# RWKV time/channel mix, multi-head attention and gated mixture of experts, fp32

A Trainium2 kernel in raw Bass, and a series of changes to it. Each change is traced through the code, then its result is given.

The kernel runs a software pipeline over the batch elements: a turn has 32 slots, and in it one element is at the head stage, one in the RWKV tail, one in the attention core and one in the expert stage. Each engine's `turn` walks the slots and calls the steps that its `HEAD`, `TAIL`, `POST` and, except on the vector engine, `CORE` tables key to a slot or half slot. The PSUM bank `psA` is shared by 28 uses per turn in the order of `USES`; PE raises `a_full` after each write and the reader raises `a_taken`. Scores go through `psS` to the maxima and through `psT` to the exponentials, and `psT` also carries the experts' hidden products, while `psY` collects one expert's output in four token chunks. All ordering across engines is by hand-written semaphore counts.

## The inputs

The reference program's inputs, by name, type and shape:

~~~text
L0_attn_x: float32 [8, 512, 128]
L0_attn_ln0_g: float32 [128]
L0_attn_ln0_b: float32 [128]
L0_attn_ln1_g: float32 [128]
L0_attn_ln1_b: float32 [128]
L0_attn_time_decay: float32 [128]
L0_attn_time_first: float32 [128]
L0_attn_tm_k: float32 [128]
L0_attn_tm_v: float32 [128]
L0_attn_tm_r: float32 [128]
L0_attn_Wk: float32 [128, 128]
L0_attn_Wv: float32 [128, 128]
L0_attn_Wr: float32 [128, 128]
L0_attn_Wo: float32 [128, 128]
L0_attn_cm_k: float32 [128]
L0_attn_cm_r: float32 [128]
L0_attn_Wck: float32 [128, 512]
L0_attn_Wcv: float32 [512, 128]
L0_attn_Wcr: float32 [128, 128]
L0_ffn_ln1_g: float32 [128]
L0_ffn_ln1_b: float32 [128]
L0_ffn_ln2_g: float32 [128]
L0_ffn_ln2_b: float32 [128]
L0_ffn_Wq: float32 [128, 128]
L0_ffn_Wk: float32 [128, 128]
L0_ffn_Wv: float32 [128, 128]
L0_ffn_Wo: float32 [128, 128]
L0_ffn_Wg: float32 [128, 8]
L0_ffn_W1: float32 [8, 128, 512]
L0_ffn_b1: float32 [8, 512]
L0_ffn_W2: float32 [8, 512, 128]
L0_ffn_b2: float32 [8, 128]
~~~

## The kernel

This version passes the check below. Parts that the changes do not touch are left out, as marked.

~~~python
from contextlib import ExitStack
import concourse.bass as bass
from concourse import mybir
F32 = mybir.dt.float32
F32R = mybir.dt.float32r
U32 = mybir.dt.uint32
ALU = mybir.AluOpType
ACT = mybir.ActivationFunctionType
AX_X = mybir.AxisListType.X
P = 128
EPS = 1e-5
VEC = ["L0_attn_ln0_g", "L0_attn_ln0_b", "L0_attn_ln1_g", "L0_attn_ln1_b", "L0_attn_time_decay",
       "L0_attn_time_first", "L0_attn_tm_k", "L0_attn_tm_v", "L0_attn_tm_r", "L0_attn_cm_k",
       "L0_attn_cm_r", "L0_ffn_ln1_g", "L0_ffn_ln1_b", "L0_ffn_ln2_g", "L0_ffn_ln2_b"]
SQUARE = ["L0_attn_Wk", "L0_attn_Wv", "L0_attn_Wr", "L0_attn_Wo", "L0_attn_Wcr",
          "L0_ffn_Wq", "L0_ffn_Wk", "L0_ffn_Wv", "L0_ffn_Wo"]
class Signal:
    def __init__(self, handle, per, start):
        self.sem, self.per, self.start = handle, per, start
    def at(self, b, k):
        return b * self.per + (k + self.start)
    def due(self, b, k):
        return not isinstance(b, int) or self.at(b, k) > self.start
class Chain:
    def __init__(self, engine, handle, per):
        self.engine, self.sem, self.per = engine, handle, per
    def begin(self, b, k=0):
        self.b, self.k = b, k
    def step(self, instruction):
        self.k += 1
        instruction.then_inc(self.sem, 1)
    def wait(self):
        self.engine.wait_ge(self.sem, self.b * self.per + self.k)
    def link(self, instruction):
        self.step(instruction)
        self.wait()
    def end(self):
        assert self.k == self.per, (self.sem, self.k, self.per)
def build(nc, t, out):
    x = t["L0_attn_x"]
    B, T, C = x.shape
    NT = T // P
    F = t["L0_attn_Wck"].shape[1]
    NF = F // P
    E = t["L0_ffn_Wg"].shape[1]
    H, DH = 16, C // 16
    G = 4
    NG = H // G
    HW = P // G
    RS = 3 * DH
    RM = RS + 2
    SCALE = float(DH) ** -0.5
    NEG = -1e38
    assert C == P and T == 512 and E == 8 and NF == 4
    with ExitStack() as ctx:
        def sb(name, shape, dt=F32):
            return ctx.enter_context(nc.sbuf_tensor(name, shape, dt))
        def bank(name, shape):
            return ctx.enter_context(nc.psum_tensor(name, shape, F32))
        def sig(name, per=1, start=0):
            return Signal(ctx.enter_context(nc.semaphore(name)), per, start)
        def sem(name):
            return ctx.enter_context(nc.semaphore(name))
# ... lines 64 to 71 left out
        NV = len(VEC)
# ... lines 73 to 84 left out
        X = sb("X", [P, NT, C])
        Z0 = sb("Z0", [P, NT, C])
        ZA = sb("ZA", [P, NT, C])
        XA = sb("XA", [P, T + 1])
        D = sb("D", [P, T])
        MK = sb("MK", [P, T])
        MV = sb("MV", [P, T])
        MR = sb("MR", [P, T])
        K = sb("K", [P, T])
        V = sb("V", [P, T])
        R = sb("R", [P, T])
        PP = sb("PP", [P, T + 1])
        EE = sb("EE", [P, 4, T])
        EV = sb("EV", [P, T])
        AA = sb("AA", [P, T + 1])
        BB = sb("BB", [P, T + 1])
        N2 = K
        D1 = D
        DD = EV
        N1 = EV
        GT = MV
        Y1 = sb("Y1", [P, NT, C])
        KK = EE
        RT = Z0
        X1 = sb("X1", [P, NT, C])
        Z1 = sb("Z1", [P, NT, C])
        HT = sb("HT", [P, T])
        QA = sb("QA", [P, NT, H, HW])
        KA = sb("KA", [P, NT, H, HW])
        VA = sb("VA", [P, NT, H, HW])
        KT = sb("KT", [P, NG, T], F32R)
# ... lines 116 to 122 left out
        NM = sb("NM", [P, NT, H])
        Q2 = sb("Q2", [P, 2, T], F32R)
        PT = sb("PT", [P, 2 * G, T])
        CT = sb("CT", [P, T])
        RD = sb("RD", [P, NT, G])
        CX = sb("CX", [P, NT, H, DH])
        Z1b = sb("Z1b", [P, NT, C])
        CXT = sb("CXT", [P, T])
        Y3 = sb("Y3", [P, NT, C])
        XZ = sb("XZ", [P, NT, C])
        RES = sb("RES", [P, NT, C])
        ZM = sb("ZM", [P, NT, C])
        MT = sb("MT", [P, T])
        MH = sb("MH", [P, T], F32R)
        ML = sb("ML", [P, T], F32R)
# ... lines 138 to 142 left out
        EX = sb("EX", [P, NT, E])
        PR = sb("PR", [P, NT, E])
        M8 = sb("M8", [P, NT, 8])
        I8 = sb("I8", [P, NT, 8], U32)
        IF = sb("IF", [P, NT, 2])
# ... lines 148 to 151 left out
        WT = sb("WT", [P, NT, E])
        WTT = CXT[0:E, :]
# ... lines 154 to 158 left out
        psY = bank("psY", [P, T])
        s_vec = sem("s_vec")
        s_sq = sem("s_sq")
        s_w1 = sem("s_w1")
        s_w2 = sem("s_w2")
        s_ident = sem("s_ident")
        s_const = sem("s_const")
        s_colT = sem("s_colT")
        s_cols = sem("s_cols")
        s_dec = sem("s_dec")
        s_wrow = sem("s_wrow")
        s_w1s = sem("s_w1s")
        USES = ["kt2", "qt2", "kt3", "qt3", "q2_1", "wo", "xc", "kk0", "kk1", "q2_2", "kk2", "kk3", "rr", "kv", "zh", "k",
                "kt0", "q2_3", "q", "ZA", "qt0", "K", "V", "R", "kt1", "qt1", "q2_0", "v"]
        def turns_late(u):
            return -1 if u.isupper() else int(u in ("q2_1", "q2_2", "q2_3", "kt2", "qt2", "kt3", "qt3"))
        def use(b, name):
            late, at = turns_late(name), USES.index(name)
            if not isinstance(b, int):
                before = use(3, name) - 3 * len(USES)
                return b * len(USES) + before
            own = b + late
            return sum(0 <= n - turns_late(u) < B and (n < own or i < at)
                       for n in range(-1, own + 1) for i, u in enumerate(USES))
        a_full = sem("a_full")
        a_taken = sem("a_taken")
# ... lines 185 to 209 left out
        NS = NG * NT * G
# ... lines 211 to 215 left out
        v_full = sig("v_full", NG * NT)
        c_full = sig("c_full", NG)
        ct_ready = sig("ct_ready", NG)
        cx_ready = sig("cx_ready", NG)
        kept = sig("kept")
        X_CTX, X_OUT, X_ROWS, X_LOGITS, X_GATE, X_BIAS = range(6)
        x_full = sig("x_full", 6)
        x_taken = sig("x_taken", 6)
        h_full = sig("h_full", E * NF)
        h_taken = sig("h_taken", E * NF, start=1)
        y_full = sig("y_full", E, start=1)
        y_taken = sig("y_taken", E, start=1)
        SCORES = (0, 4, 4, 4, 4, 0, 0, 0)
        def score_tiles(k):
            return range(sum(SCORES[:k]), sum(SCORES[:k + 1]))
        def expert_chunk(s):
            return divmod((s - 6) % SLOTS, NT)
        c_stats = sig("c_stats")
        c_rstd = sig("c_rstd")
        zm_ready = sig("zm_ready")
        ml_ready = sig("ml_ready")
        ex_ready = sig("ex_ready")
        wt_ready = sig("wt_ready")
        out_done = sig("out_done", 16, start=16)
        dve_h, dve_a, dve_c = sem("dve_h"), sem("dve_a"), sem("dve_c")
        dve_m, dve_x = sem("dve_m"), sem("dve_x")
        pool_h, pool_a, pool_c = sem("pool_h"), sem("pool_a"), sem("pool_c")
        def chunk(ap, c):
            return ap[:, c * P:(c + 1) * P]
        def heads(ap):
            return ap.rearrange("p (c h d) -> p c h d", h=H, d=DH)
        def tokens(ap):
            return ap.rearrange("p (c n) -> p c n", c=NT)
# ... lines 249 to 256 left out
        SLOTS, PER = 8 * NG, 8
        FIRST, FIRST_HEAD = 6, 20
        def roles(tail, head, core, post, first=FIRST):
            for s in range(first, SLOTS):
                yield s, tail, head, core, post, None
            for s in range(FIRST):
                yield s, head, None, tail, core, post
# ... lines 264 to 272 left out
        def extras(s, *parts):
            for b, table in parts:
                if b is not None:
                    for step in table.get(s, ()):
                        step(b)
# ... lines 278 to 284 left out
            def load(b):
                if x_used.due(b, 0):
                    sp.wait_ge(x_used.sem, x_used.at(b, 0))
                sp.dma_start(X[:, :, :], x[b].rearrange("(c p) n -> p c n", p=P)).then_inc(x_in.sem, 16)
            def store(b):
                sp.wait_ge(y_taken.sem, y_taken.at(b, E))
                sp.dma_start(out[b].rearrange("(c p) n -> p c n", p=P), RES[:, :, :]).then_inc(out_done.sem, 16)
# ... lines 292 to 310 left out
        N_VEC, N_SQ, N_CONST = 16 * (NV + 1), 16 * (len(SQUARE) + 4), 10 + E
        @block.gpsimd
        def _(pool):
# ... lines 314 to 347 left out
            def shift(b, u):
                pool.wait_ge(a_taken, use(b, u) + 1)
                return pool.tensor_tensor(D[:, :], XA[:, 1:T + 1], XA[:, 0:T], ALU.subtract)
            def head_norm(b):
                own_h.begin(b)
                pool.wait_ge(h_stats.sem, h_stats.at(b, 1))
                apart(pool)
                rstd(own_h, mvH, rsH, True).then_inc(h_rstd.sem, 1)
                own_h.end()
            def head_shift(b):
                shift(b, "ZA").then_inc(hd_ready.sem, 1)
            def head_sigmoid(b):
                pool.wait_ge(a_taken, use(b, "R") + 1)
                apart(pool)
                pool.tensor_scalar(R[:, :], R[:, :], 0.5, 0.5, ALU.mult, ALU.add).then_inc(r_ready.sem, 1)
            def side(b):
                pool.wait_ge(exps_ready.sem, exps_ready.at(b, 1))
                pool.tensor_tensor(N2[:, :], EE[:, 3, :], V[:, :], ALU.mult).then_inc(n2_ready.sem, 1)
            def wkv_out(b):
                own_a.begin(b)
                pool.wait_ge(bb_ready.sem, bb_ready.at(b, 1))
                own_a.link(pool.tensor_tensor(D1[:, :], EE[:, 2, :], BB[:, 0:T], ALU.mult))
                pool.tensor_tensor(D1[:, :], D1[:, :], EE[:, 3, :], ALU.add).then_inc(d1_ready.sem, 1)
            def residual(b):
                pool.wait_ge(za_ready.sem, za_ready.at(b, 1))
                pool.tensor_tensor(Y1[:, :, :], Y1[:, :, :], X[:, :, :], ALU.add).then_inc(y1x_ready.sem, 1)
            def sigmoid(b):
                pool.wait_ge(a_taken, use(b, "rr") + 1)
                apart(pool)
                pool.tensor_scalar(RT[:, :, :], RT[:, :, :], 0.5, 0.5, ALU.mult, ALU.add).then_inc(rt_ready.sem, 1)
            def norm_1(b):
                own_a.begin(b, 1)
                pool.wait_ge(a_stats.sem, a_stats.at(b, 1))
                apart(pool)
                rstd(own_a, mvA, rsA, False).then_inc(a_rstd.sem, 1)
            def tail_shift(b):
                shift(b, "xc").then_inc(d_ready.sem, 1)
            def square(b):
                for f in range(NF):
                    pool.wait_ge(a_taken, use(b, f"kk{f}") + 1)
                    pool.tensor_tensor(KK[:, f, :], KK[:, f, :], KK[:, f, :], ALU.mult).then_inc(kk_ready.sem, 1)
            def norm_2(b):
                own_a.begin(b, 2)
                pool.wait_ge(a_stats.sem, a_stats.at(b, 2))
                apart(pool)
                rstd(own_a, mvA, rsA, True).then_inc(a_rstd.sem, 1)
                own_a.end()
            def residual_2(b):
                pool.wait_ge(a_rstd.sem, a_rstd.at(b, 2))
                apart(pool)
# ... lines 398 to 404 left out
                    pool.wait_ge(y_taken.sem, y_taken.at(b - 1, 1))
                pool.tensor_tensor(XZ[:, :, :], X1[:, :, :], Z1[:, :, :], ALU.add)
                pool.tensor_scalar(Z1b[:, :, :], Z1[:, :, :], 1.0, None, ALU.mult).then_inc(kept.sem, 1)
            def c_norm(b):
                own_c.begin(b)
                pool.wait_ge(c_stats.sem, c_stats.at(b, 1))
                apart(pool)
                rstd(own_c, mvC, rsC, False).then_inc(c_rstd.sem, 1)
                own_c.end()
            def c_split(b):
                pool.wait_ge(x_taken.sem, x_taken.at(b, X_ROWS + 1))
                pool.tensor_tensor(ML[:, :], MT[:, :], MH[:, :].bitcast(F32), ALU.subtract).then_inc(ml_ready.sem, 1)
            HEAD = {21: (head_norm,), 24.5: (head_shift,), 27.5: (head_sigmoid,)}
            TAIL = {1: (side,), 3.5: (wkv_out,), 9: (norm_1,), 10.5: (tail_shift,), 11.5: (residual,), 13: (square,), 15.5: (sigmoid,), 17: (norm_2,),
                    18: (residual_2,)}
            CORE = {12: (keep,)}
            POST = {0: (c_norm,), 3: (c_split,)}
            def turn(*elements):
                for s, tail, head, core, post, past in roles(*elements):
                    for at in (s, s + 0.5):
                        extras(at, (post, POST), (core, CORE), (tail, TAIL), (head, HEAD))
            over(pool, turn)
        @block.scalar
        def _(act):
            act.wait_ge(s_colT, 1)
            act.activation(cols[:, :], psA[:, 0:NV + E * NF], ACT.Copy).then_inc(s_cols, 1)
            act.wait_ge(s_cols, 1)
            act.activation(wdec[:, :], col["L0_attn_time_decay"], ACT.Exp).then_inc(s_dec, 1)
            act.wait_ge(s_const, N_CONST)
            act.activation(idle_act[:, :], half[:, 0:1], ACT.Copy).then_inc(h_taken.sem, 1)
            def affine(dst, src, g, c):
                return act.activation(dst, src, ACT.Identity, bias=col[c], scale=col[g])
            def head_rows(b):
                act.wait_ge(a_full, use(b, "ZA") + 1)
                affine(XA[:, 1:T + 1], psA[:, :], "L0_attn_ln0_g", "L0_attn_ln0_b").then_inc(a_taken, 1)
            def head_k(b):
                act.wait_ge(a_full, use(b, "K") + 1)
                act.activation(K[:, :], psA[:, :], ACT.Copy).then_inc(a_taken, 1)
            def head_v(b):
                act.wait_ge(a_full, use(b, "V") + 1)
                act.activation(V[:, :], psA[:, :], ACT.Copy).then_inc(a_taken, 1)
            def head_r(b):
                act.wait_ge(a_full, use(b, "R") + 1)
                act.activation(R[:, :], psA[:, :], ACT.Tanh, scale=0.5).then_inc(a_taken, 1)
            def wkv_exps(b):
                act.wait_ge(args_ready.sem, args_ready.at(b, 1))
                act.activation(EE[:, :, :], EE[:, :, :], ACT.Exp).then_inc(exps_ready.sem, 1)
            def rows_1(b):
                act.wait_ge(a_full, use(b, "xc") + 1)
                affine(XA[:, 1:T + 1], psA[:, :], "L0_attn_ln1_g", "L0_attn_ln1_b").then_inc(a_taken, 1)
            def relu(f):
                def step(b):
                    act.wait_ge(a_full, use(b, f"kk{f}") + 1)
                    act.activation(KK[:, f, :], psA[:, :], ACT.Relu).then_inc(a_taken, 1)
                return step
            def receptance(b):
                act.wait_ge(a_full, use(b, "rr") + 1)
                act.activation(RT[:, :, :], tokens(psA[:, :]), ACT.Tanh, scale=0.5).then_inc(a_taken, 1)
            def rows_2(b):
                act.wait_ge(a_full, use(b, "zh") + 1)
                affine(HT[:, :], psA[:, :], "L0_ffn_ln1_g", "L0_ffn_ln1_b").then_inc(a_taken, 1)
            def split_k(b):
                act.wait_ge(a_full, use(b, "k") + 1)
                act.activation(KA[:, :, :, 0:DH].bitcast(F32R), heads(psA[:, :]), ACT.Copy).then_inc(hi_ready.sem, 1)
                act.wait_ge(hi_ready.sem, hi_ready.at(b, 1))
                act.activation(KA[:, :, :, 2 * DH:RS], KA[:, :, :, 0:DH], ACT.Copy).then_inc(hi_copied.sem, 1)
            def split_q(b):
                act.wait_ge(a_full, use(b, "q") + 1)
                act.activation(QA[:, :, :, 0:DH].bitcast(F32R), heads(psA[:, :]), ACT.Copy).then_inc(hi_ready.sem, 1)
                act.wait_ge(hi_ready.sem, hi_ready.at(b, 2))
                act.activation(QA[:, :, :, DH:2 * DH], QA[:, :, :, 0:DH], ACT.Copy).then_inc(hi_copied.sem, 1)
            def take_kt(g):
                def step(b):
                    act.wait_ge(a_full, use(b, f"kt{g}") + 1)
                    act.activation(KT[:, g, :], psA[:, :], ACT.Copy).then_inc(a_taken, 1)
                return step
            def take_qt(g):
                def step(b):
                    act.wait_ge(a_full, use(b, f"qt{g}") + 1)
                    act.activation(Q1[:, g, :], psA[:, :], ACT.Copy).then_inc(a_taken, 1)
                return step
            def take_v(b):
                if v_full.due(b, 0):
                    act.wait_ge(v_full.sem, v_full.at(b, 0))
                act.wait_ge(a_full, use(b, "v") + 1)
                act.activation(VA[:, :, :, 0:DH], heads(psA[:, :]), ACT.Copy).then_inc(a_taken, 1)
            def q2(b, g):
                act.wait_ge(a_full, use(b, f"q2_{g}") + 1)
                act.activation(Q2[:, g % 2, :], psA[:, :], ACT.Copy).then_inc(a_taken, 1)
# ... lines 494 to 500 left out
            def c_ctx(b):
                act.wait_ge(x_full.sem, x_full.at(b, X_CTX + 1))
                act.activation(CXT[:, :], psX[:, :], ACT.Copy).then_inc(x_taken.sem, 1)
            def c_norm(b):
                act.wait_ge(x_full.sem, x_full.at(b, X_ROWS + 1))
                affine(MH[:, :], psX[:, :], "L0_ffn_ln2_g", "L0_ffn_ln2_b")
                affine(MT[:, :], psX[:, :], "L0_ffn_ln2_g", "L0_ffn_ln2_b").then_inc(x_taken.sem, 1)
            def c_gate(b):
                act.wait_ge(x_taken.sem, x_taken.at(b, X_LOGITS + 1))
                act.activation(EX[:, :, :], EX[:, :, :], ACT.Exp).then_inc(ex_ready.sem, 1)
            def c_gate_t(b):
                act.wait_ge(x_full.sem, x_full.at(b, X_GATE + 1))
                act.activation(WTT, psX[0:E, :], ACT.Copy).then_inc(x_taken.sem, 1)
            def gelu(b, e, f):
                if f == 0 and y_full.due(b, e - 1):
                    act.wait_ge(y_full.sem, y_full.at(b, e - 1))
                act.wait_ge(h_full.sem, h_full.at(b, e * NF + f + 1))
                act.activation(H1[:, e % 2, f, :], psT[:, f % 2, :], ACT.Gelu_apprx_tanh,
                               bias=cols[:, NV + e * NF + f:NV + e * NF + f + 1]).then_inc(h_taken.sem, 1)
            HEAD = {23.5: (head_rows,), 26: (head_k,), 26.5: (head_v,), 27: (head_r,)}
            TAIL = {0: (wkv_exps,), 10: (rows_1,), 12: (relu(0),), 12.5: (relu(1),), 14: (relu(2),), 14.5: (relu(3),), 15: (receptance,),
                    19: (rows_2,), 20: (split_k,), 21: (take_kt(0),), 22: (split_q,), 24.5: (take_qt(0),), 28: (take_kt(1),), 28.5: (take_qt(1),), 30.5: (take_v,)}
            CORE = {0.5: (take_kt(2),), 1: (take_qt(2),), 2: (take_kt(3),), 3: (take_qt(3),)}
            POST = {2: (c_norm,), 4: (c_gate,), 13: (c_gate_t,)}
            def turn(*elements):
                for s, tail, head, core, post, past in roles(*elements):
                    g, k = divmod(s, PER)
                    for i in range(2):
                        extras(s + i / 2, (post, POST), (core, CORE), (head, HEAD), (tail, TAIL))
                        if k < NT and core is not None:
                            exps(core, g, k, 2 * i)
                            exps(core, g, k, 2 * i + 1)
                        if k >= NT and post is not None:
                            gelu(post, 2 * g + (k - NT) // 2, (k - NT) % 2 * 2 + i)
                        if k == 5 and i == 0:
                            nxt = core if g + 1 < NG else tail
                            if nxt is not None:
                                q2(nxt, (g + 1) % NG)
                    if s == SLOTS - 1 and core is not None:
                        c_ctx(core)
            over(act, turn)
        @block.tensor
        def _(pe):
            pe.wait_ge(s_ident, 2)
            pe.wait_ge(s_vec, N_VEC)
            pe.transpose(psA[:, 0:NV + E * NF], rows[:, :], ident[0:NV + E * NF, 0:NV + E * NF]).then_inc(s_colT, 1)
            pe.wait_ge(s_cols, 1)
            pe.wait_ge(s_const, N_CONST)
            pe.wait_ge(s_sq, N_SQ)
            def transposes(dst, src):
                for c in range(NT):
                    last = pe.transpose(chunk(dst, c), src[:, c, :], ident[:, :])
                return last
            def to_tokens(dst, src, w):
                for c in range(NT):
                    last = pe.matmul(chunk(dst, c), chunk(src, c), w, start=True, stop=True)
                return last
            def head_rows(b):
                pe.wait_ge(zh_ready.sem, zh_ready.at(b, 1))
                if not isinstance(b, int) or b > 0:
                    pe.wait_ge(a_taken, use(b, "ZA"))
                transposes(psA, ZA).then_inc(a_full, 1)
            def head_k(b):
                pe.wait_ge(hmix_ready.sem, hmix_ready.at(b, 1))
                pe.wait_ge(a_taken, use(b, "K"))
                pe.matmul(psA[:, :], sq["L0_attn_Wk"][:, :], MK[:, :], start=True, stop=True).then_inc(a_full, 1)
            def head_v(b):
                pe.wait_ge(hmix_ready.sem, hmix_ready.at(b, 2))
                pe.wait_ge(a_taken, use(b, "V"))
                pe.matmul(psA[:, :], sq["L0_attn_Wv"][:, :], MV[:, :], start=True, stop=True).then_inc(a_full, 1)
            def head_r(b):
                pe.wait_ge(hmix_ready.sem, hmix_ready.at(b, 3))
                pe.wait_ge(a_taken, use(b, "R"))
                pe.matmul(psA[:, :], sq["L0_attn_Wr"][:, :], MR[:, :], start=True, stop=True).then_inc(a_full, 1)
            def time_mix_out(b):
                pe.wait_ge(g_ready.sem, g_ready.at(b, 1))
                pe.wait_ge(a_taken, use(b, "wo"))
                to_tokens(psA, GT, sq["L0_attn_Wo"][:, :]).then_inc(a_full, 1)
            def rows_1(b):
                pe.wait_ge(za_ready.sem, za_ready.at(b, 1))
                pe.wait_ge(a_taken, use(b, "xc"))
                transposes(psA, ZA).then_inc(a_full, 1)
            def channel_mix_in(f):
                def step(b):
                    if f == 0:
                        pe.wait_ge(mix_ready.sem, mix_ready.at(b, 1))
                    pe.wait_ge(a_taken, use(b, f"kk{f}"))
                    pe.matmul(psA[:, :], chunk(wck, f), MK[:, :], start=True, stop=True).then_inc(a_full, 1)
                return step
            def receptance(b):
                pe.wait_ge(mix_ready.sem, mix_ready.at(b, 2))
                pe.wait_ge(a_taken, use(b, "rr"))
                to_tokens(psA, MR, sq["L0_attn_Wcr"][:, :]).then_inc(a_full, 1)
            def channel_mix_out():
# ... lines 595 to 598 left out
                return last
            def channel_mix(b):
                pe.wait_ge(kk_ready.sem, kk_ready.at(b, NF))
                pe.wait_ge(a_taken, use(b, "kv"))
                channel_mix_out().then_inc(a_full, 1)
            def rows_2(b):
                pe.wait_ge(za_ready.sem, za_ready.at(b, 2))
                pe.wait_ge(a_taken, use(b, "zh"))
                transposes(psA, ZA).then_inc(a_full, 1)
            def project_k(b):
                pe.wait_ge(a_taken, use(b, "zh") + 1)
                pe.wait_ge(a_taken, use(b, "k"))
                to_tokens(psA, HT, sq["L0_ffn_Wk"][:, :]).then_inc(a_full, 1)
            def project_q(b):
                pe.wait_ge(a_taken, use(b, "q"))
                to_tokens(psA, HT, sq["L0_ffn_Wq"][:, :]).then_inc(a_full, 1)
            def project_v(b):
                pe.wait_ge(a_taken, use(b, "v"))
                to_tokens(psA, HT, sq["L0_ffn_Wv"][:, :]).then_inc(a_full, 1)
            def turn_k(g):
                def step(b):
                    pe.wait_ge(hi_copied.sem, hi_copied.at(b, 1))
                    pe.wait_ge(a_taken, use(b, f"kt{g}"))
                    transposes(psA, KA[:, :, g * G:(g + 1) * G, :].rearrange("p c h w -> p c (h w)")).then_inc(a_full, 1)
                return step
            def turn_q(g):
                def step(b):
                    pe.wait_ge(hi_copied.sem, hi_copied.at(b, 2))
                    pe.wait_ge(a_taken, use(b, f"qt{g}"))
                    transposes(psA, QA[:, :, g * G:(g + 1) * G, :].rearrange("p c h w -> p c (h w)")).then_inc(a_full, 1)
                return step
            def score(b, g, u):
                c, j = divmod(u, G)
                n = g * NT * G + u
                if u == 0:
                    pe.wait_ge(a_taken, use(b, f"qt{g}") + 1)
                if s_taken.due(b, n - 1):
                    pe.wait_ge(s_taken.sem, s_taken.at(b, n - 1))
                r = slice(j * HW, j * HW + RS)
                pe.matmul(psS[:, n % 2, :], chunk(Q1[r, g, :], c), KT[r, g, :],
                          start=True, stop=True).then_inc(s_full.sem, 1)
# ... lines 640 to 643 left out
            def score_t(b, post, g, c, j):
                n = g * NT * G + c * G + j
                if c == 0 and j == 0:
                    pe.wait_ge(a_taken, use(b, f"q2_{g}") + 1)
                    if post is not None and h_taken.due(post, 2 * NF * g):
                        pe.wait_ge(h_taken.sem, h_taken.at(post, 2 * NF * g))
                if t_taken.due(b, n - 1):
                    pe.wait_ge(t_taken.sem, t_taken.at(b, n - 1))
                r = slice(j * HW, j * HW + RM)
                pe.matmul(psT[:, n % 2, :], chunk(KT[r, g, :], c), Q2[r, g % 2, :],
                          start=True, stop=True).then_inc(t_full.sem, 1)
            def times_v(b, g, c):
                pe.wait_ge(t_taken.sem, t_taken.at(b, g * NT * G + (c + 1) * G))
                if c == 0:
                    if cx_ready.due(b, g):
                        pe.wait_ge(cx_ready.sem, cx_ready.at(b, g))
                for j in range(G):
                    r = slice(j * HW, (j + 1) * HW)
                    last = pe.matmul(psV[r, :], VA[:, c, g * G + j, :], PT[:, (c % 2) * G + j, :],
                                     start=(c == 0), stop=(c == NT - 1))
                last.then_inc(v_full.sem, 1)
            def context(b, g):
                pe.wait_ge(ct_ready.sem, ct_ready.at(b, g + 1))
                for c in range(NT):
                    last = pe.transpose(chunk(psV, c), chunk(CT, c), ident[:, :])
                last.then_inc(c_full.sem, 1)
            def c_ctx(b):
                pe.wait_ge(cx_ready.sem, cx_ready.at(b, NG))
                if x_taken.due(b, X_CTX):
                    pe.wait_ge(x_taken.sem, x_taken.at(b, X_CTX))
                transposes(psX, CX[:, :, :, :].rearrange("p c h d -> p c (h d)")).then_inc(x_full.sem, 1)
            def c_out(b):
                pe.wait_ge(x_taken.sem, x_taken.at(b, X_OUT))
                to_tokens(psX, CXT, sq["L0_ffn_Wo"][:, :]).then_inc(x_full.sem, 1)
# ... lines 678 to 692 left out
            def c_bias(b):
                pe.wait_ge(x_taken.sem, x_taken.at(b, X_BIAS))
                to_tokens(psX, WTT, b2[:, :]).then_inc(x_full.sem, 1)
            def hidden(b, core, e, f):
# ... lines 697 to 699 left out
                if n % (2 * NF) == 0 and core is not None:
                    pe.wait_ge(t_taken.sem, t_taken.at(core, (n // (2 * NF) + 1) * NT * G))
                elif n > 1:
                    pe.wait_ge(h_taken.sem, h_taken.at(b, n - 1))
# ... lines 704 to 707 left out
                if n == 0:
                    pe.wait_ge(ml_ready.sem, ml_ready.at(b, 1))
                pe.matmul(bank, w1h[:, e, w], ML[:, :], start=False, stop=True).then_inc(h_full.sem, 1)
            def expert(b, e, c, f):
                if c == 0 and f == 0:
                    pe.wait_ge(s_w2, 16)
                    pe.wait_ge(h_taken.sem, h_taken.at(b, (e + 1) * NF))
                    pe.wait_ge(y_taken.sem, y_taken.at(b, e))
                last = pe.matmul(chunk(psY, c), chunk(H1[:, e % 2, f, :], c), w2[:, e, f, :],
                                 start=(f == 0), stop=(f == NF - 1))
                if c == NT - 1 and f == NF - 1:
                    last.then_inc(y_full.sem, 1)
            HEAD = {23.5: (head_rows,), 26: (head_k,), 26.5: (head_v,), 27: (head_r,)}
            TAIL = {8: (time_mix_out,), 10: (rows_1,), 12: (channel_mix_in(0),), 12.5: (channel_mix_in(1),),
                    14: (channel_mix_in(2),), 14.5: (channel_mix_in(3),), 15: (receptance,), 15.5: (channel_mix,), 19: (rows_2,),
                    20: (project_k,), 21: (turn_k(0),), 22: (project_q,), 24: (turn_q(0),), 28: (turn_k(1),), 28.5: (turn_q(1),),
                    30.5: (project_v,)}
            CORE = {0.5: (turn_k(2),), 1: (turn_q(2),), 2: (turn_k(3),), 3: (turn_q(3),)}
            POST = {0: (c_out,), 2: (c_norm,), 3: (c_logits,), 12.5: (c_gate,), 13.5: (c_bias,)}
            def turn(*elements):
                for s, tail, head, core, post, past in roles(*elements):
                    g, k = divmod(s, PER)
                    nxt = core if g + 1 < NG else tail
                    tiles = score_tiles(k) if nxt is not None else ()
                    now = (post, POST), (core, CORE), (head, HEAD), (tail, TAIL)
                    e, c = expert_chunk(s)
                    experts = past if s < FIRST else post
                    early, late = c == NT - 1, c == 0
                    if early and experts is not None:
                        for f in range(NF):
                            expert(experts, e, c, f)
                    extras(s, *now)
                    if k < NT:
                        for j in range(G):
                            if core is not None:
                                score_t(core, post, g, k, j)
                            if j >= G - len(tiles):
                                score(nxt, (g + 1) % NG, tiles[j - G + len(tiles)])
                            if not early and not late and experts is not None:
                                expert(experts, e, c, j)
                            if k and j == 1 and core is not None:
                                times_v(core, g, k - 1)
                            if j == 1:
                                extras(s + 0.5, *now)
                    else:
                        for u in tiles[:len(tiles) // 2]:
                            score(nxt, (g + 1) % NG, u)
                        if k == NT and core is not None:
                            times_v(core, g, NT - 1)
                        if k == 5 and nxt is not None:
                            q2(nxt, (g + 1) % NG)
                        if post is not None:
                            hidden(post, core, 2 * g + (k - NT) // 2, (k - NT) % 2 * 2)
                        if not early and not late and experts is not None:
                            for f in range(NF):
                                expert(experts, e, c, f)
                        for u in tiles[len(tiles) // 2:]:
                            score(nxt, (g + 1) % NG, u)
                        extras(s + 0.5, *now)
                        if post is not None:
                            hidden(post, core, 2 * g + (k - NT) // 2, (k - NT) % 2 * 2 + 1)
                        if k == 5 and core is not None:
                            context(core, g)
                    if late and experts is not None:
                        for f in range(NF):
                            expert(experts, e, c, f)
                    if s == SLOTS - 1 and core is not None:
                        c_ctx(core)
            over(pe, turn)
        @block.vector
        def _(dve):
# ... lines 779 to 791 left out
            def split_w1():
                dve.wait_ge(s_w1, 16)
                dve.tensor_copy(w1h[:, :, :], w1).then_inc(s_wrow, 1)
                dve.wait_ge(s_wrow, 4)
                dve.tensor_tensor(w1l[:, :, :], w1, w1h[:, :, :].bitcast(F32), ALU.subtract).then_inc(s_w1s, 1)
# ... lines 797 to 810 left out
            def mix(dst, name):
                return dve.scalar_tensor_tensor(out=dst[:, :], in0=D[:, :], scalar=col[name], in1=XA[:, 0:T],
                                                op0=ALU.mult, op1=ALU.add)
            def head_stats(b):
                own_h.begin(b)
                dve.wait_ge(x_in.sem, x_in.at(b, 16))
                stats(own_h, X, stH, mvH).then_inc(h_stats.sem, 1)
            def head_norm(b):
                dve.wait_ge(h_rstd.sem, h_rstd.at(b, 1))
                normed(ZA, X, mvH, rsH[:, 3, :]).then_inc(zh_ready.sem, 1)
                normed(Z0, X, mvH, rsH[:, 0, :])
            def head_mixes(b):
                dve.wait_ge(hd_ready.sem, hd_ready.at(b, 1))
                for m, n in ((MK, "L0_attn_tm_k"), (MV, "L0_attn_tm_v"), (MR, "L0_attn_tm_r")):
                    mix(m, n).then_inc(hmix_ready.sem, 1)
            def wkv_args(b):
                dve.wait_ge(a_taken, use(b, "K") + 1)
                own_h.link(dve.tensor_tensor_scan(PP[:, 1:T + 1], wrow[:, :], K[:, :], NEG, ALU.add, ALU.max))
# ... lines 829 to 835 left out
                own_h.end()
            def wkv_bb(b):
                dve.wait_ge(exps_ready.sem, exps_ready.at(b, 1))
                dve.tensor_tensor_scan(BB[:, 1:T + 1], EE[:, 0, :], EE[:, 1, :], 0.0, ALU.mult, ALU.add).then_inc(bb_ready.sem, 1)
            def wkv_ev(b):
                own_a.begin(b)
                dve.wait_ge(a_taken, use(b, "V") + 1)
                own_a.step(dve.tensor_tensor(EV[:, :], EE[:, 1, :], V[:, :], ALU.mult))
            def wkv_aa(b):
                own_a.begin(b, 1)
                own_a.wait()
# ... lines 847 to 864 left out
            def norm_1(b):
                dve.wait_ge(a_rstd.sem, a_rstd.at(b, 1))
                normed(ZA, Y1, mvA, rsA[:, 0, :]).then_inc(za_ready.sem, 1)
# ... lines 868 to 884 left out
            def norm_2(b):
                dve.wait_ge(a_rstd.sem, a_rstd.at(b, 2))
                normed(ZA, X1, mvA, rsA[:, 3, :]).then_inc(za_ready.sem, 1)
            def split_k(b):
                dve.wait_ge(hi_ready.sem, hi_ready.at(b, 1))
                dve.tensor_tensor(KA[:, :, :, DH:2 * DH], heads(psA[:, :]), KA[:, :, :, 0:DH],
                                  ALU.subtract).then_inc(a_taken, 1)
            def split_q(b):
                dve.wait_ge(hi_ready.sem, hi_ready.at(b, 2))
                dve.tensor_tensor(QA[:, :, :, 2 * DH:RS], heads(psA[:, :]), QA[:, :, :, 0:DH],
                                  ALU.subtract).then_inc(a_taken, 1)
            def maximum(b, g, u):
                c, j = divmod(u, G)
                n = g * NT * G + u
                dve.wait_ge(s_full.sem, s_full.at(b, n + 1))
                dve.tensor_reduce(NM[:, c, g * G + j:g * G + j + 1], psS[:, n % 2, :], AX_X, ALU.max,
                                  negate=True).then_inc(s_taken.sem, 1)
# ... lines 902 to 908 left out
            def context_t(b, g):
                dve.wait_ge(v_full.sem, v_full.at(b, (g + 1) * NT))
                dve.tensor_copy(CT[:, :], psV[:, :]).then_inc(ct_ready.sem, 1)
            def context(b, g):
                dve.wait_ge(c_full.sem, c_full.at(b, g + 1))
                if g == 0:
                    own_x.begin(b)
                    if x_full.due(b - 1, X_CTX + 1):
                        dve.wait_ge(x_full.sem, x_full.at(b - 1, X_CTX + 1))
                ctx4 = psV[:, :].rearrange("p (c j w) -> p c j w", c=NT, w=HW)
                own_x.link(dve.reciprocal(RD[:, :, :], ctx4[:, :, :, DH]))
                dve.tensor_tensor(CX[:, :, g * G:(g + 1) * G, :], ctx4[:, :, :, 0:DH],
                                  RD[:, :, :].unsqueeze(3).to_broadcast([P, NT, G, DH]), ALU.mult).then_inc(cx_ready.sem, 1)
                if g == NG - 1:
                    own_x.end()
# ... lines 924 to 931 left out
            def c_norm(b):
                dve.wait_ge(c_rstd.sem, c_rstd.at(b, 1))
                normed(ZM, Y3, mvC, rsC[:, 0, :]).then_inc(zm_ready.sem, 1)
            def bc(v):
                return v.unsqueeze(2).to_broadcast([P, NT, E])
# ... lines 937 to 968 left out
            def c_bias(b):
                dve.wait_ge(x_full.sem, x_full.at(b, X_BIAS + 1))
                dve.wait_ge(y_taken.sem, y_taken.at(b, 2))
                dve.tensor_tensor(RES[:, :, :], tokens(psX[:, :]), RES[:, :, :], ALU.add).then_inc(x_taken.sem, 1)
            def add_expert(b, e):
                dve.wait_ge(y_full.sem, y_full.at(b, e + 1))
                if e == 0:
                    dve.wait_ge(wt_ready.sem, wt_ready.at(b, 1))
                    dve.wait_ge(out_done.sem, out_done.at(b, 0))
                elif e == 2:
                    dve.wait_ge(x_taken.sem, x_taken.at(b, X_BIAS + 1))
                else:
                    dve.wait_ge(y_taken.sem, y_taken.at(b, e))
                before = XZ if e == 0 else RES
                for c in range(NT):
                    last = dve.scalar_tensor_tensor(out=RES[:, c, :], in0=chunk(psY, c), scalar=WT[:, c, e:e + 1],
                                                    in1=before[:, c, :], op0=ALU.mult, op1=ALU.add)
                last.then_inc(y_taken.sem, 1)
            HEAD = {21: (head_stats,), 23: (head_norm,), 25: (head_mixes,), 29: (wkv_args,)}
            TAIL = {2: (wkv_bb,), 2.5: (wkv_ev,), 3.5: (wkv_aa,), 5: (wkv_out,), 8.5: (stats_1,), 9.5: (norm_1,), 11.5: (mixes,), 16: (stats_2,), 18: (norm_2,),
                    20.5: (split_k,), 22: (split_q,)}
            POST = {0: (c_ctx,), 1.5: (c_norm,), 3: (c_gate,), 6.5: (c_top,), 14.5: (c_bias,)}
            def turn(*elements):
                for s, tail, head, core, post, past in roles(*elements):
                    g, k = divmod(s, PER)
                    nxt = core if g + 1 < NG else tail
                    tiles = score_tiles(k) if nxt is not None else ()
                    now = (post, POST), (tail, TAIL), (head, HEAD)
                    e, c = expert_chunk(s)
                    experts = past if s < FIRST else post
                    if k == 5 and core is not None:
                        context_t(core, g)
                    extras(s, *now)
                    for u in tiles[:len(tiles) // 2]:
                        maximum(nxt, (g + 1) % NG, u)
                    if k < NT:
                        extras(s + 0.5, *now)
                    for u in tiles[len(tiles) // 2:]:
                        maximum(nxt, (g + 1) % NG, u)
                    if k == NT and nxt is not None:
                        maxima_beside_q(nxt, (g + 1) % NG)
                    if k == 6 and core is not None:
                        context(core, g)
                    if k >= NT:
                        extras(s + 0.5, *now)
                    if c == NT - 1 and experts is not None:
                        add_expert(experts, e)
                if elements[0] is None and elements[1] is not None:
                    split_w1()
            over(dve, turn)
_INS = VEC + SQUARE + ["L0_attn_x", "L0_attn_Wck", "L0_attn_Wcv", "L0_ffn_Wg", "L0_ffn_W1", "L0_ffn_b1",
                       "L0_ffn_W2", "L0_ffn_b2"]
def kernel(**inputs):
    import numpy as _np
    import concourse.bacc as _bacc
    from concourse import mybir as _mybir
    from concourse.bass_utils import run_bass_kernel_spmd as _run
    nc = _bacc.Bacc("TRN2", target_bir_lowering=False, num_devices=1)
    arrays, args = {}, {}
    for name in _INS:
        a = _np.ascontiguousarray(inputs[name])
        arrays[f"in_{name}_dram"] = a
        args[name] = nc.dram_tensor(f"in_{name}_dram", a.shape, _mybir.dt.from_np(a.dtype), kind="ExternalInput").ap()
    shape = inputs["L0_attn_x"].shape
    out = nc.dram_tensor("out_0_dram", shape, _mybir.dt.float32, kind="ExternalOutput").ap()
# ... lines 1034 to 1037 left out
~~~

## The check

Each version is built for the chip and then run in the instruction-level simulator with its race detector on. The run must end, and the outputs must be finite and agree with the reference within bounds. A version can fail by a data race (a PSUM bank conflict among them), a semaphore race, a deadlock, NaN or inf, wrong values, a read of memory that it has not written, or a refusal by the build. The simulator fills memory that was never written with NaN and refuses most reads of bytes that still belong to an earlier tile.

## Change 1, to the kernel above

~~~diff
--- before.py
+++ after.py
@@ -225,9 +225,10 @@
         h_taken = sig("h_taken", E * NF, start=1)
         y_full = sig("y_full", E, start=1)
         y_taken = sig("y_taken", E, start=1)
-        SCORES = (0, 4, 4, 4, 4, 0, 0, 0)
-        def score_tiles(k):
-            return range(sum(SCORES[:k]), sum(SCORES[:k + 1]))
+        SCORES, SCORES_0 = (0, 4, 4, 4, 4, 0, 0, 0), (0, 4, 4, 4, 4, 0, 0, 0)
+        def score_tiles(g, k):
+            a = SCORES if g else SCORES_0
+            return range(sum(a[:k]), sum(a[:k + 1]))
         def expert_chunk(s):
             return divmod((s - 6) % SLOTS, NT)
         c_stats = sig("c_stats")
@@ -414,7 +415,7 @@
             def c_split(b):
                 pool.wait_ge(x_taken.sem, x_taken.at(b, X_ROWS + 1))
                 pool.tensor_tensor(ML[:, :], MT[:, :], MH[:, :].bitcast(F32), ALU.subtract).then_inc(ml_ready.sem, 1)
-            HEAD = {21: (head_norm,), 24.5: (head_shift,), 27.5: (head_sigmoid,)}
+            HEAD = {20.5: (head_norm,), 23: (head_shift,), 26.5: (head_sigmoid,)}
             TAIL = {1: (side,), 3.5: (wkv_out,), 9: (norm_1,), 10.5: (tail_shift,), 11.5: (residual,), 13: (square,), 15.5: (sigmoid,), 17: (norm_2,),
                     18: (residual_2,)}
             CORE = {12: (keep,)}
@@ -517,7 +518,7 @@
                 act.wait_ge(h_full.sem, h_full.at(b, e * NF + f + 1))
                 act.activation(H1[:, e % 2, f, :], psT[:, f % 2, :], ACT.Gelu_apprx_tanh,
                                bias=cols[:, NV + e * NF + f:NV + e * NF + f + 1]).then_inc(h_taken.sem, 1)
-            HEAD = {23.5: (head_rows,), 26: (head_k,), 26.5: (head_v,), 27: (head_r,)}
+            HEAD = {22.5: (head_rows,), 25: (head_k,), 25.5: (head_v,), 26: (head_r,)}
             TAIL = {0: (wkv_exps,), 10: (rows_1,), 12: (relu(0),), 12.5: (relu(1),), 14: (relu(2),), 14.5: (relu(3),), 15: (receptance,),
                     19: (rows_2,), 20: (split_k,), 21: (take_kt(0),), 22: (split_q,), 24.5: (take_qt(0),), 28: (take_kt(1),), 28.5: (take_qt(1),), 30.5: (take_v,)}
             CORE = {0.5: (take_kt(2),), 1: (take_qt(2),), 2: (take_kt(3),), 3: (take_qt(3),)}
@@ -717,9 +718,9 @@
                                  start=(f == 0), stop=(f == NF - 1))
                 if c == NT - 1 and f == NF - 1:
                     last.then_inc(y_full.sem, 1)
-            HEAD = {23.5: (head_rows,), 26: (head_k,), 26.5: (head_v,), 27: (head_r,)}
+            HEAD = {22.5: (head_rows,), 25: (head_k,), 25.5: (head_v,), 26: (head_r,)}
             TAIL = {8: (time_mix_out,), 10: (rows_1,), 12: (channel_mix_in(0),), 12.5: (channel_mix_in(1),),
-                    14: (channel_mix_in(2),), 14.5: (channel_mix_in(3),), 15: (receptance,), 15.5: (channel_mix,), 19: (rows_2,),
+                    14: (channel_mix_in(2),), 14.5: (channel_mix_in(3),), 15: (receptance,), 16: (channel_mix,), 19: (rows_2,),
                     20: (project_k,), 21: (turn_k(0),), 22: (project_q,), 24: (turn_q(0),), 28: (turn_k(1),), 28.5: (turn_q(1),),
                     30.5: (project_v,)}
             CORE = {0.5: (turn_k(2),), 1: (turn_q(2),), 2: (turn_k(3),), 3: (turn_q(3),)}
@@ -728,7 +729,7 @@
                 for s, tail, head, core, post, past in roles(*elements):
                     g, k = divmod(s, PER)
                     nxt = core if g + 1 < NG else tail
-                    tiles = score_tiles(k) if nxt is not None else ()
+                    tiles = score_tiles((g + 1) % NG, k) if nxt is not None else ()
                     now = (post, POST), (core, CORE), (head, HEAD), (tail, TAIL)
                     e, c = expert_chunk(s)
                     experts = past if s < FIRST else post
@@ -737,13 +738,16 @@
                         for f in range(NF):
                             expert(experts, e, c, f)
                     extras(s, *now)
+                    if k == 0 and not early and not late and experts is not None:
+                        for f in range(NF):
+                            expert(experts, e, c, f)
                     if k < NT:
                         for j in range(G):
                             if core is not None:
                                 score_t(core, post, g, k, j)
                             if j >= G - len(tiles):
                                 score(nxt, (g + 1) % NG, tiles[j - G + len(tiles)])
-                            if not early and not late and experts is not None:
+                            if not early and not late and experts is not None and k > 0:
                                 expert(experts, e, c, j)
                             if k and j == 1 and core is not None:
                                 times_v(core, g, k - 1)
@@ -984,20 +988,22 @@
                     last = dve.scalar_tensor_tensor(out=RES[:, c, :], in0=chunk(psY, c), scalar=WT[:, c, e:e + 1],
                                                     in1=before[:, c, :], op0=ALU.mult, op1=ALU.add)
                 last.then_inc(y_taken.sem, 1)
-            HEAD = {21: (head_stats,), 23: (head_norm,), 25: (head_mixes,), 29: (wkv_args,)}
-            TAIL = {2: (wkv_bb,), 2.5: (wkv_ev,), 3.5: (wkv_aa,), 5: (wkv_out,), 8.5: (stats_1,), 9.5: (norm_1,), 11.5: (mixes,), 16: (stats_2,), 18: (norm_2,),
+            HEAD = {20: (head_stats,), 21.5: (head_norm,), 24: (head_mixes,), 29: (wkv_args,)}
+            TAIL = {2: (wkv_bb,), 2.5: (wkv_ev,), 3.5: (wkv_aa,), 5: (wkv_out,), 8.5: (stats_1,), 9.5: (norm_1,), 11.5: (mixes,), 16.5: (stats_2,), 18: (norm_2,),
                     20.5: (split_k,), 22: (split_q,)}
             POST = {0: (c_ctx,), 1.5: (c_norm,), 3: (c_gate,), 6.5: (c_top,), 14.5: (c_bias,)}
             def turn(*elements):
                 for s, tail, head, core, post, past in roles(*elements):
                     g, k = divmod(s, PER)
                     nxt = core if g + 1 < NG else tail
-                    tiles = score_tiles(k) if nxt is not None else ()
+                    tiles = score_tiles((g + 1) % NG, k) if nxt is not None else ()
                     now = (post, POST), (tail, TAIL), (head, HEAD)
                     e, c = expert_chunk(s)
                     experts = past if s < FIRST else post
                     if k == 5 and core is not None:
                         context_t(core, g)
+                    if k == 5 and c == NT - 1 and experts is not None:
+                        add_expert(experts, e)
                     extras(s, *now)
                     for u in tiles[:len(tiles) // 2]:
                         maximum(nxt, (g + 1) % NG, u)
@@ -1011,7 +1017,7 @@
                         context(core, g)
                     if k >= NT:
                         extras(s + 0.5, *now)
-                    if c == NT - 1 and experts is not None:
+                    if k == 1 and c == NT - 1 and experts is not None:
                         add_expert(experts, e)
                 if elements[0] is None and elements[1] is not None:
                     split_w1()
~~~

The change moves several head and tail steps to other slots, issues `k == 0` expert matmuls before `score_t`, splits `SCORES` by group, and runs `add_expert` earlier at `k == 5`. Two things are to be checked: whether PE and ACT still visit `psA` in `USES` order without a cyclic wait on `a_taken`, and whether `head_norm` overwrites `ZA` only after `rows_2` has read it.

PE's keys give `project_q` 22, `head_rows` 22.5, `turn_q(0)` 24, `head_k` 25, `head_v` 25.5, `head_r` 26, `turn_k(1)` 28. ACT's readers stand at 22, 22.5, 24.5, 25, 25.5, 26, 28. Both follow `"q", "ZA", "qt0", "K", "V", "R", "kt1"`, and `channel_mix` at 16 stays between "rr" and "zh". PE's `head_v` comes after `score_t` j = 1 and needs "K", which ACT takes ahead of slot 25's `exps`. `head_rows` needs "q" from the vector engine's `split_q` (22) and `zh_ready` from 21.5, behind Pool's 20.5 and `head_stats` at 20. `hmix_ready` comes from 24, behind Pool's 23 and ACT's 22.5. `add_expert` at k = 5 needs chunk 3, which PE issues first in the same slot. Each of these waits points to work queued earlier. The moved k = 0 experts are chunk 2 and carry no wait.

`rows_2` transposes `ZA` at 19. `project_k` (20) waits for `use(b, "zh") + 1`; ACT's `split_k` waits for that product and raises `hi_ready`; the vector engine's `split_k` waits for it at 20.5. `head_norm` at 21.5 is behind that wait in a strict FIFO, so the transposes have finished before `ZA` is overwritten.

Verdict: it passes the check.

Result: the version passed the check.

## Change 2, on top of change 1

~~~diff
--- before.py
+++ after.py
@@ -168,8 +168,8 @@
         s_dec = sem("s_dec")
         s_wrow = sem("s_wrow")
         s_w1s = sem("s_w1s")
-        USES = ["kt2", "qt2", "kt3", "qt3", "q2_1", "wo", "xc", "kk0", "kk1", "q2_2", "kk2", "kk3", "rr", "kv", "zh", "k",
-                "kt0", "q2_3", "q", "ZA", "qt0", "K", "V", "R", "kt1", "qt1", "q2_0", "v"]
+        USES = ["kt2", "qt2", "kt3", "qt3", "q2_1", "wo", "xc", "kk0", "kk1", "q2_2", "kk2", "kk3", "rr", "kv",
+                "zh", "k", "kt0", "q2_3", "q", "ZA", "qt0", "K", "V", "R", "kt1", "qt1", "q2_0", "v"]
         def turns_late(u):
             return -1 if u.isupper() else int(u in ("q2_1", "q2_2", "q2_3", "kt2", "qt2", "kt3", "qt3"))
         def use(b, name):
@@ -416,8 +416,8 @@
                 pool.wait_ge(x_taken.sem, x_taken.at(b, X_ROWS + 1))
                 pool.tensor_tensor(ML[:, :], MT[:, :], MH[:, :].bitcast(F32), ALU.subtract).then_inc(ml_ready.sem, 1)
             HEAD = {20.5: (head_norm,), 23: (head_shift,), 26.5: (head_sigmoid,)}
-            TAIL = {1: (side,), 3.5: (wkv_out,), 9: (norm_1,), 10.5: (tail_shift,), 11.5: (residual,), 13: (square,), 15.5: (sigmoid,), 17: (norm_2,),
-                    18: (residual_2,)}
+            TAIL = {1: (side,), 3.5: (wkv_out,), 9: (norm_1,), 10.5: (tail_shift,), 11.5: (residual,),
+                    13: (square,), 15.5: (sigmoid,), 17: (norm_2,), 18: (residual_2,)}
             CORE = {12: (keep,)}
             POST = {0: (c_norm,), 3: (c_split,)}
             def turn(*elements):
@@ -519,8 +519,9 @@
                 act.activation(H1[:, e % 2, f, :], psT[:, f % 2, :], ACT.Gelu_apprx_tanh,
                                bias=cols[:, NV + e * NF + f:NV + e * NF + f + 1]).then_inc(h_taken.sem, 1)
             HEAD = {22.5: (head_rows,), 25: (head_k,), 25.5: (head_v,), 26: (head_r,)}
-            TAIL = {0: (wkv_exps,), 10: (rows_1,), 12: (relu(0),), 12.5: (relu(1),), 14: (relu(2),), 14.5: (relu(3),), 15: (receptance,),
-                    19: (rows_2,), 20: (split_k,), 21: (take_kt(0),), 22: (split_q,), 24.5: (take_qt(0),), 28: (take_kt(1),), 28.5: (take_qt(1),), 30.5: (take_v,)}
+            TAIL = {0: (wkv_exps,), 10: (rows_1,), 12: (relu(0),), 12.5: (relu(1),), 14: (relu(2),),
+                    14.5: (relu(3),), 15: (receptance,), 19: (rows_2,), 20: (split_k,), 21: (take_kt(0),),
+                    22: (split_q,), 24.5: (take_qt(0),), 28: (take_kt(1),), 28.5: (take_qt(1),), 30.5: (take_v,)}
             CORE = {0.5: (take_kt(2),), 1: (take_qt(2),), 2: (take_kt(3),), 3: (take_qt(3),)}
             POST = {2: (c_norm,), 4: (c_gate,), 13: (c_gate_t,)}
             def turn(*elements):
@@ -720,9 +721,9 @@
                     last.then_inc(y_full.sem, 1)
             HEAD = {22.5: (head_rows,), 25: (head_k,), 25.5: (head_v,), 26: (head_r,)}
             TAIL = {8: (time_mix_out,), 10: (rows_1,), 12: (channel_mix_in(0),), 12.5: (channel_mix_in(1),),
-                    14: (channel_mix_in(2),), 14.5: (channel_mix_in(3),), 15: (receptance,), 16: (channel_mix,), 19: (rows_2,),
-                    20: (project_k,), 21: (turn_k(0),), 22: (project_q,), 24: (turn_q(0),), 28: (turn_k(1),), 28.5: (turn_q(1),),
-                    30.5: (project_v,)}
+                    14: (channel_mix_in(2),), 14.5: (channel_mix_in(3),), 15: (receptance,), 16: (channel_mix,),
+                    19: (rows_2,), 20: (project_k,), 21: (turn_k(0),), 22: (project_q,), 24: (turn_q(0),),
+                    28: (turn_k(1),), 28.5: (turn_q(1),), 30.5: (project_v,)}
             CORE = {0.5: (turn_k(2),), 1: (turn_q(2),), 2: (turn_k(3),), 3: (turn_q(3),)}
             POST = {0: (c_out,), 2: (c_norm,), 3: (c_logits,), 12.5: (c_gate,), 13.5: (c_bias,)}
             def turn(*elements):
@@ -989,8 +990,8 @@
                                                     in1=before[:, c, :], op0=ALU.mult, op1=ALU.add)
                 last.then_inc(y_taken.sem, 1)
             HEAD = {20: (head_stats,), 21.5: (head_norm,), 24: (head_mixes,), 29: (wkv_args,)}
-            TAIL = {2: (wkv_bb,), 2.5: (wkv_ev,), 3.5: (wkv_aa,), 5: (wkv_out,), 8.5: (stats_1,), 9.5: (norm_1,), 11.5: (mixes,), 16.5: (stats_2,), 18: (norm_2,),
-                    20.5: (split_k,), 22: (split_q,)}
+            TAIL = {2: (wkv_bb,), 2.5: (wkv_ev,), 3.5: (wkv_aa,), 5: (wkv_out,), 8.5: (stats_1,), 9.5: (norm_1,),
+                    11.5: (mixes,), 16.5: (stats_2,), 18: (norm_2,), 20.5: (split_k,), 22: (split_q,)}
             POST = {0: (c_ctx,), 1.5: (c_norm,), 3: (c_gate,), 6.5: (c_top,), 14.5: (c_bias,)}
             def turn(*elements):
                 for s, tail, head, core, post, past in roles(*elements):
@@ -1002,8 +1003,6 @@
                     experts = past if s < FIRST else post
                     if k == 5 and core is not None:
                         context_t(core, g)
-                    if k == 5 and c == NT - 1 and experts is not None:
-                        add_expert(experts, e)
                     extras(s, *now)
                     for u in tiles[:len(tiles) // 2]:
                         maximum(nxt, (g + 1) % NG, u)
@@ -1017,7 +1016,7 @@
                         context(core, g)
                     if k >= NT:
                         extras(s + 0.5, *now)
-                    if k == 1 and c == NT - 1 and experts is not None:
+                    if c == NT - 1 and experts is not None:
                         add_expert(experts, e)
                 if elements[0] is None and elements[1] is not None:
                     split_w1()
~~~

The change re-wraps `USES` and several step tables and replaces the two `add_expert` call sites on the vector engine by one at the slot's end. Two things are to be checked: whether `add_expert` runs once per expert, in an order that meets the `y_taken` waits of `expert` and `c_bias`, and whether the re-wrapped tables keep every key and function.

`c == NT - 1` holds where `s % 4` is 1: slots 9, 13, 17, 21, 25, 29, then 1 and 5, which are experts 0 to 7 in order. These are the slots with k = 1 or 5, so the single site makes the same eight calls as the version it starts from, the odd experts now at the slot's end. `expert` with c = 0 waits for `y_taken.at(b, e)`, which is 8b + e + 1; that needs `add_expert` for e - 1 in slot 4e + 5, while PE's wait is at the end of slot 4e + 6. `c_bias` (14.5) needs 8b + 3, met by slots 9 and 13 ahead of it on the queue. Expert 2's addition in slot 17 waits for `c_bias`. In slot 21, `head_norm` now precedes expert 3's addition; its `h_rstd` comes from Pool's 20.5, fed by `head_stats` at 20, so no circle arises. In slots 29 and 5, `wkv_args` and `wkv_out` precede the addition, as they do in the kernel above.

A line break inside brackets changes no element. `USES` keeps 28 names in order. The `TAIL` tables keep 9 keys on Pool, 15 on ACT, 16 on PE (with `channel_mix` at 16) and 11 on the vector engine (with `stats_2` at 16.5), each with its function.

Verdict: it passes the check.

Result: the version passed the check.

## Change 3, to the kernel above

~~~diff
--- before.py
+++ after.py
@@ -984,9 +984,9 @@
                     last = dve.scalar_tensor_tensor(out=RES[:, c, :], in0=chunk(psY, c), scalar=WT[:, c, e:e + 1],
                                                     in1=before[:, c, :], op0=ALU.mult, op1=ALU.add)
                 last.then_inc(y_taken.sem, 1)
-            HEAD = {21: (head_stats,), 23: (head_norm,), 25: (head_mixes,), 29: (wkv_args,)}
-            TAIL = {2: (wkv_bb,), 2.5: (wkv_ev,), 3.5: (wkv_aa,), 5: (wkv_out,), 8.5: (stats_1,), 9.5: (norm_1,), 11.5: (mixes,), 16: (stats_2,), 18: (norm_2,),
-                    20.5: (split_k,), 22: (split_q,)}
+            HEAD = {20: (head_stats,), 21.5: (head_norm,), 24: (head_mixes,), 29: (wkv_args,)}
+            TAIL = {2: (wkv_bb,), 2.5: (wkv_ev,), 3.5: (wkv_aa,), 5: (wkv_out,), 8.5: (stats_1,), 9.5: (norm_1,),
+                    11.5: (mixes,), 16.5: (stats_2,), 18: (norm_2,), 20.5: (split_k,), 22: (split_q,)}
             POST = {0: (c_ctx,), 1.5: (c_norm,), 3: (c_gate,), 6.5: (c_top,), 14.5: (c_bias,)}
             def turn(*elements):
                 for s, tail, head, core, post, past in roles(*elements):
~~~

On the vector engine alone, `head_stats`, `head_norm` and `head_mixes` move to earlier slots and `stats_2` moves half a slot later. Two things are to be checked: whether `head_mixes` at 24 can wait on `hd_ready` without holding up the work that leads to it, and whether `head_norm` at 21.5 writes `ZA` and `Z0` only after the tail's last reads of them.

`head_mixes` (24) waits for `hd_ready`, raised by Pool's `head_shift` at 24.5. That step waits for `use(b, "ZA") + 1`, raised by ACT's `head_rows` at 23.5, which waits for PE's transposes at 23.5. PE needs `zh_ready` from `head_norm` (21.5), "q" taken by `split_q` (22) and, for expert 4's chunk 0 in slot 22, `add_expert` for expert 3 in slot 21. All three precede `head_mixes` on the vector queue. The `h_rstd` that `head_norm` needs comes from Pool's 21, after `head_stats` at 20. Nothing leading to `hd_ready` stands behind the wait at 24.

The tail's `rows_2` reads `ZA` at 19. PE's `project_k` follows, ACT's `split_k` raises `hi_ready` after it, and the vector engine waits for that at 20.5, ahead of `head_norm`. For `Z0`, the alias is `RT = Z0`: Pool's `sigmoid` (15.5) precedes Pool's `head_norm` on every core's FIFO, so `h_rstd` covers it. On the vector engine the only tail step after 21.5 is `split_q`, which touches `psA` and `QA`. Both writes come after the reads.

Verdict: it passes the check.

Result: the version passed the check.

## Change 4, on top of change 1

~~~diff
--- before.py
+++ after.py
@@ -518,7 +518,7 @@
                 act.wait_ge(h_full.sem, h_full.at(b, e * NF + f + 1))
                 act.activation(H1[:, e % 2, f, :], psT[:, f % 2, :], ACT.Gelu_apprx_tanh,
                                bias=cols[:, NV + e * NF + f:NV + e * NF + f + 1]).then_inc(h_taken.sem, 1)
-            HEAD = {22.5: (head_rows,), 25: (head_k,), 25.5: (head_v,), 26: (head_r,)}
+            HEAD = {23.5: (head_rows,), 26: (head_k,), 26.5: (head_v,), 27: (head_r,)}
             TAIL = {0: (wkv_exps,), 10: (rows_1,), 12: (relu(0),), 12.5: (relu(1),), 14: (relu(2),), 14.5: (relu(3),), 15: (receptance,),
                     19: (rows_2,), 20: (split_k,), 21: (take_kt(0),), 22: (split_q,), 24.5: (take_qt(0),), 28: (take_kt(1),), 28.5: (take_qt(1),), 30.5: (take_v,)}
             CORE = {0.5: (take_kt(2),), 1: (take_qt(2),), 2: (take_kt(3),), 3: (take_qt(3),)}
~~~

The scalar engine's `HEAD` steps `head_rows`, `head_k`, `head_v` and `head_r` each move one slot later, while the other engines' tables stay. Two things are to be checked: whether PE's `a_taken` wait in `head_v` at 25.5 can be met without the `score_t` tiles queued behind it, and whether ACT still takes `psA` in `USES` order around `take_qt(0)` and `take_kt(1)`.

PE's slot 25 (g = 3, k = 1) runs `head_k` in `extras(s, *now)`, then `score_t` for j = 0 and 1, then at `j == 1` the half-slot extras, which hold `head_v`; `score_t` for j = 2 and 3 comes after. `head_v` waits for `use(b, "V")`, a count that includes "K", the name just before "V". "K" is taken by ACT's `head_k`, now keyed 26. ACT first runs slot 25's four `exps(core, 3, 1, ...)` calls, the last two on the tiles of j = 2 and 3.

With a core element present the circle closes. PE's `head_v` needs ACT's `head_k`; ACT's strict FIFO holds that behind the exponential of tile j = 2; that tile is written by `score_t` j = 2; and matmuls start in program order (the Trainium skill, "PSUM — Partial Sum Buffer"), so it stays behind `head_v`.

ACT's keys 24.5, 26, 26.5, 27 and 28 still follow `"qt0", "K", "V", "R", "kt1"`, so no use is swapped. PE parks on `a_taken`, one short, for ever.

Verdict: it deadlocks.

Result: the version deadlocked.

~~~text
DeadlockException: Deadlock detected!
simulate(): machine quiescent with 41 timeline(s) still parked — deadlock:
  core 0 I-2624: parked on DeviceAcquire { device: Engine { engine: PE, component: WAIT_STAGE }, role: OTHER, parts: DeviceParts { mask: 65535, mode: 0 } }
  core 0 I-2624: parked on SemWait { wait: SyncWait { sync_type: semaphore, id: 112, ant_name: Some("a_taken"), wait_mode: sem_ge_imm, wait_value: Some(47), wait_reg: None }, receive_overhead_ns: 29 }
  core 0 I-2626: parked on DeviceAcquire { device: Engine { engine: PE, component: WAIT_STAGE }, role: OTHER, parts: DeviceParts { mask: 65535, mode: 0 } }
  core 0 I-2628: parked on DeviceAcquire { device: Engine { engine: PE, component: WAIT_STAGE }, role: OTHER, parts: DeviceParts { mask: 65535, mode: 0 } }
[cut]
~~~

## Change 5, on top of change 1

~~~diff
--- before.py
+++ after.py
@@ -225,7 +225,7 @@
         h_taken = sig("h_taken", E * NF, start=1)
         y_full = sig("y_full", E, start=1)
         y_taken = sig("y_taken", E, start=1)
-        SCORES, SCORES_0 = (0, 4, 4, 4, 4, 0, 0, 0), (0, 4, 4, 4, 4, 0, 0, 0)
+        SCORES, SCORES_0 = (2, 4, 4, 3, 3, 0, 0, 0), (0, 4, 4, 4, 4, 0, 0, 0)
         def score_tiles(g, k):
             a = SCORES if g else SCORES_0
             return range(sum(a[:k]), sum(a[:k + 1]))
@@ -988,8 +988,8 @@
                     last = dve.scalar_tensor_tensor(out=RES[:, c, :], in0=chunk(psY, c), scalar=WT[:, c, e:e + 1],
                                                     in1=before[:, c, :], op0=ALU.mult, op1=ALU.add)
                 last.then_inc(y_taken.sem, 1)
-            HEAD = {20: (head_stats,), 21.5: (head_norm,), 24: (head_mixes,), 29: (wkv_args,)}
-            TAIL = {2: (wkv_bb,), 2.5: (wkv_ev,), 3.5: (wkv_aa,), 5: (wkv_out,), 8.5: (stats_1,), 9.5: (norm_1,), 11.5: (mixes,), 16.5: (stats_2,), 18: (norm_2,),
+            HEAD = {21: (head_stats,), 23: (head_norm,), 25: (head_mixes,), 29: (wkv_args,)}
+            TAIL = {2: (wkv_bb,), 2.5: (wkv_ev,), 3.5: (wkv_aa,), 5: (wkv_out,), 8.5: (stats_1,), 9.5: (norm_1,), 11.5: (mixes,), 16: (stats_2,), 18: (norm_2,),
                     20.5: (split_k,), 22: (split_q,)}
             POST = {0: (c_ctx,), 1.5: (c_norm,), 3: (c_gate,), 6.5: (c_top,), 14.5: (c_bias,)}
             def turn(*elements):
~~~

The change gives groups other than 0 the score split `(2, 4, 4, 3, 3, 0, 0, 0)` and moves `head_stats`, `head_norm`, `head_mixes` and `stats_2` on the vector engine. Two things are to be checked: whether `score` and `maximum` cover the same sixteen tiles in the same order with operands ready, and whether PE's `zh_ready` and `hmix_ready` waits are met without a cycle.

The running sums of `(2, 4, 4, 3, 3, 0, 0, 0)` are 2, 6, 10, 13, 16, so `score_tiles` yields tiles 0-1, 2-5, 6-9, 10-12 and 13-15. PE and the vector engine both call it with `(g + 1) % NG` and walk it upwards, and `maxima_beside_q` follows the last maximum at k = 4. The first tiles now fall in slots 0, 8 and 16, for groups 1, 2 and 3. ACT takes "qt1", "qt2" and "qt3" at 28.5, 1 and 3, each after its "kt", so the operands exist. Group 0, whose "qt0" is taken at 24.5, uses `SCORES_0` and starts in slot 25.

`head_rows` on PE (22.5) waits for `head_norm`, now at 23. Ahead of that on the vector engine stand `head_stats` (21), which feeds Pool's 20.5; `split_q`, fed by PE's 22; and slot 22's `context`, fed by PE's slot 21. `head_k` (25) waits for `head_mixes` (25), which runs before slot 25's maxima; slot 24 has none. Its `hd_ready` comes from Pool's 23, after ACT's 22.5. No wait reaches work behind PE's own.

Verdict: it passes the check.

Result: the version passed the check.
